# A change to a kernel

A Trainium2 kernel in Tile. Each change is traced through the code before it is run; then its result is given, and at the end why.

## The inputs

The reference program's inputs, by name, type and shape:

~~~text
x: float32 [8, 56, 56, 192]
L0_conv_p_w: float32 [576, 192]
L0_conv_p_b: float32 [576]
L0_conv_q_w: float32 [576, 192]
L0_conv_q_b: float32 [576]
L0_conv_v_w: float32 [576, 192]
L0_conv_v_b: float32 [576]
L0_conv_o_w: float32 [192, 576]
L0_conv_o_b: float32 [192]
L0_conv_slope: float32 [1, 576]
L0_conv_t1_w0: float32 [32, 1]
L0_conv_t1_b0: float32 [32]
L0_conv_t1_ws: float32 [3, 32, 32]
L0_conv_t1_bs: float32 [3, 32]
L0_conv_t1_wo: float32 [576, 32]
L0_conv_t1_bo: float32 [576]
L0_conv_t2_w0: float32 [32, 1]
L0_conv_t2_b0: float32 [32]
L0_conv_t2_ws: float32 [3, 32, 32]
L0_conv_t2_bs: float32 [3, 32]
L0_conv_t2_wo: float32 [576, 32]
L0_conv_t2_bo: float32 [576]
L1_conv_p_w: float32 [576, 192]
L1_conv_p_b: float32 [576]
L1_conv_q_w: float32 [576, 192]
L1_conv_q_b: float32 [576]
L1_conv_v_w: float32 [576, 192]
L1_conv_v_b: float32 [576]
L1_conv_o_w: float32 [192, 576]
L1_conv_o_b: float32 [192]
L1_conv_slope: float32 [1, 576]
L1_conv_t1_w0: float32 [32, 1]
L1_conv_t1_b0: float32 [32]
L1_conv_t1_ws: float32 [3, 32, 32]
L1_conv_t1_bs: float32 [3, 32]
L1_conv_t1_wo: float32 [576, 32]
L1_conv_t1_bo: float32 [576]
L1_conv_t2_w0: float32 [32, 1]
L1_conv_t2_b0: float32 [32]
L1_conv_t2_ws: float32 [3, 32, 32]
L1_conv_t2_bs: float32 [3, 32]
L1_conv_t2_wo: float32 [576, 32]
L1_conv_t2_bo: float32 [576]
L2_conv_dw_kernel: float32 [7, 7, 1, 192]
L2_conv_dw_bias: float32 [192]
L2_conv_ln_gamma: float32 [192]
L2_conv_ln_beta: float32 [192]
L2_conv_w0: float32 [192, 768]
L2_conv_b0: float32 [768]
L2_conv_w1: float32 [768, 192]
L2_conv_b1: float32 [192]
L2_conv_gamma: float32 [192]
L3_conv_Wq: float32 [192, 192]
L3_conv_Wk: float32 [192, 192]
L3_conv_Wv: float32 [192, 192]
L3_conv_Wfc: float32 [192, 192]
L3_conv_bfc: float32 [192]
L3_conv_pos_embedding: float32 [13, 13]
~~~

## The kernel

This version passes the check below. Parts that the changes do not touch are left out, as marked.

~~~python
import math
from contextlib import ExitStack
import numpy as np
import concourse.bacc as bacc
import concourse.bass as bass
import concourse.tile as tile
from concourse import mybir
from concourse.bass_utils import run_bass_kernel_spmd
from concourse.masks import make_identity
F32 = mybir.dt.float32
AF = mybir.ActivationFunctionType
ALU = mybir.AluOpType
AX = mybir.AxisListType
PSUM = bass.MemoryType.PSUM
DRAM = bass.MemoryType.DRAM
B, H, W, C = 8, 56, 56, 192
T = H * W
HALF = [slice(0, 64), slice(64, 128)]
CH = 96
TT = 448
NT = T // TT
D1 = 576
DC = 64
GN_EPS = 1e-5
def view(ap, offset, dims):
    return bass.AP(ap.tensor, ap.offset + offset, [ap.ap[0], *dims])
def chunked(ap):
    return ap.rearrange("(k p) t -> p k t", p=CH)
class Net:
    def __init__(self, ctx, tc, dram, inputs):
        self.tc, self.nc, self.dram, self.inp = tc, tc.nc, dram, inputs
        nc = self.nc
        self.const = ctx.enter_context(tc.tile_pool(name="const", bufs=1))
        self.ident = self.const.tile([128, 128], F32, name="ident")
        make_identity(nc, self.ident)
        self.pmat = self.const.tile([128, 6, 128], F32, name="pmat")
        nc.sync.dma_start(self.pmat, inputs["pmat"])
        self.gneps = self.const.tile([128, 1], F32, name="gneps")
        nc.gpsimd.memset(self.gneps, GN_EPS)
    def gn_apply(self, out, x, gn, b, k):
        self.nc.vector.tensor_scalar(
            out, x, gn[:, k, b, 0:1], gn[:, k, b, 1:2], ALU.mult, ALU.add
        )
    def pair_gn_tile(self, name):
        return self.const.tile([128, B // 2, 3, 2], F32, name=name)
    def pair_gn_finish(self, pool, st, gn, j):
        nc = self.nc
        mv = pool.tile([128, 3, 2], F32, name="gn_mv", bufs=2)
        for k in range(3):
            nc.vector.bn_aggr(mv[:, k, :], st[:, k].rearrange("p t s -> p (t s)"))
        def grouped(v):
            ps = self.bank2()[:, 0]
            for m, o, i, n in (
                (0, 0, 0, 2), (1, 0, 2, 1), (2, 1, 2, 1), (3, 2, 2, 1), (4, 2, 0, 1), (5, 2, 1, 1)
            ):
                nc.tensor.matmul(
                    ps[:, o : o + n],
                    self.pmat[:, m, :],
                    v[:, i : i + n],
                    start=m == 0,
                    stop=m == 5,
                )
            return ps[:, :3]
        mean = pool.tile([128, 3], F32, name="gn_mean", bufs=2)
        nc.vector.tensor_copy(mean, grouped(mv[:, :, 0]))
        dev = pool.tile([128, 3], F32, name="gn_dev", bufs=2)
        nc.vector.tensor_sub(dev, mv[:, :, 0], mean)
        nc.vector.tensor_mul(dev, dev, dev)
        nc.vector.tensor_add(dev, dev, mv[:, :, 1])
        std = pool.tile([128, 3], F32, name="gn_std", bufs=2)
        nc.scalar.activation(std, grouped(dev), AF.Sqrt, bias=self.gneps)
        nc.vector.reciprocal(gn[:, j, :, 0], std)
        nc.vector.scalar_tensor_tensor(
            gn[:, j, :, 1], mean, -1.0, gn[:, j, :, 0], ALU.mult, ALU.mult
        )
    def load_pair(self, to, xs, j, tok):
        self.nc.sync.dma_start(to, xs[j, :, :, tok].rearrange("k p t -> p k t"))
    def store_pair(self, xs, j, tok, of):
        self.nc.gpsimd.dma_start(xs[j, :, :, tok].rearrange("k p t -> p k t"), of)
    def store_samples(self, xs, j, tok, of):
        for s in range(2):
            self.nc.gpsimd.dma_start(xs[j + 4 * s, 0:128, tok], of[:, s, :])
            self.nc.gpsimd.dma_start(xs[j + 4 * s, 128:C, tok], of[HALF[s], 2, :])
    def decay_tables(self, L, p, tables):
        nc, inp = self.nc, self.inp
        tv = p.tile([32, 111], F32, name="tv", bufs=1)
        nc.sync.dma_start(tv, inp["tvec"])
        pows = []
        for c in range(5):
            m = min(128, D1 - 128 * c)
            sl = p.tile([128, 1], F32, name="sl")
            nc.sync.dma_start(sl[:m], inp[f"{L}_slope"][128 * c : 128 * c + m, :])
            nc.vector.tensor_scalar(sl[:m], sl[:m], 0.0, 1.0, ALU.max, ALU.min)
            nc.vector.tensor_scalar(sl[:m], sl[:m], 1.0 - 0.95, 0.95, ALU.mult, ALU.add)
            pw = p.tile([128, 64], F32, name="pw", bufs=5)
            nc.gpsimd.memset(pw[:m, 0:1], 1.0)
            n = 1
            while n < 64:
                nc.vector.tensor_scalar(
                    pw[:m, n : 2 * n], pw[:m, 0:n], sl[:m], None, ALU.mult
                )
                n *= 2
                if n < 64:
                    sq = p.tile([128, 1], F32, name="sl")
                    nc.vector.tensor_mul(sq[:m], sl[:m], sl[:m])
                    sl = sq
            pows.append(pw)
        for d in range(2):
            t = f"{L}_t{d + 1}"
            w0 = p.tile([32, 2], F32, name="w0")
            nc.sync.dma_start(w0[:, 0:1], inp[f"{t}_w0"])
            nc.sync.dma_start(w0[:, 1:2], inp[f"{t}_b0"])
            ws = p.tile([32, 3, 32], F32, name="ws")
            nc.sync.dma_start(ws, inp[f"{t}_ws"])
            bs = p.tile([32, 3], F32, name="bs")
            nc.sync.dma_start(bs, inp[f"{t}_bs"])
            wo = p.tile([32, D1], F32, name="wo")
            nc.sync.dma_start(wo, inp[f"{t}_wo"])
            bo = p.tile([128, 5], F32, name="bo")
            nc.sync.dma_start(bo, inp[f"{t}_bo"])
            h = p.tile([32, 111], F32, name="h")
            nc.vector.tensor_scalar(h, tv, w0[:, 0:1], w0[:, 1:2], ALU.mult, ALU.add)
            nc.vector.tensor_scalar(h, h, 0.0, None, ALU.max)
            for i in range(3):
                hp = self.bank2()[:32, 0, :111]
                nc.tensor.matmul(hp, ws[:, i, :], h, start=True, stop=True)
                h = p.tile([32, 111], F32, name="h")
                nc.vector.tensor_scalar(h, hp, bs[:, i : i + 1], 0.0, ALU.add, ALU.max)
            for c in range(5):
                m = min(128, D1 - 128 * c)
# ... lines 131 to 134 left out
                a = p.tile([128, 112], F32, name="a")
                nc.gpsimd.memset(a[:m, 111:112], 0.0)
                back = view(pows[c][:m], 55, [[-1, 55]])
                for lo, hi, dec in ((0, 55, back), (55, 111, pows[c][:m, 0:56])):
                    nc.vector.scalar_tensor_tensor(
                        view(a[:m], 110 - lo, [[-1, hi - lo]]),
                        ap[:m, lo:hi],
                        bo[:m, c : c + 1],
                        dec,
                        ALU.add,
                        ALU.mult,
                    )
                nc.sync.dma_start(tables[d][128 * c : 128 * c + m, :], a[:m])
    def input_stats(self, xs, gn, j0, p):
        nc = self.nc
        for j in (j0, j0 + 1):
            st = self.tp.tile([128, 3, 14, 6], F32, name="st", bufs=2)
            for t in range(NT):
                x = p.tile([128, 3, TT], F32, name="x", bufs=7)
                self.load_pair(x, xs, j, slice(t * TT, (t + 1) * TT))
                for k in range(3):
                    nc.vector.bn_stats(st[:, k, t, :], x[:, k, :])
            self.pair_gn_finish(self.tp, st[:, :, :NT], gn, j)
    def tno_qv(self, L, j0, xs, gn, qv):
        nc, p, inp = self.nc, self.tp, self.inp
        GT = 256
        wb = p.tile([128, 3, 2 * D1], F32, name="wq", bufs=1)
# ... lines 162 to 164 left out
        def load(g):
            t0, n = g * GT, min(GT, T - g * GT)
            x = p.tile([128, 2, 3, GT], F32, name="t6")
            of = xs[j0 : j0 + 2, :, :, t0 : t0 + n].rearrange("j k p t -> p (j k) t")
            nc.sync.dma_start(x[:, :, :, :n].rearrange("p j k t -> p (j k) t"), of)
            return x, t0, n
        def normalize(x, t0, n):
            for j in range(2):
                for k in range(3):
                    nc.scalar.activation(
                        x[:, j, k, :n],
                        x[:, j, k, :n],
                        AF.Identity,
                        bias=gn[:, j0 + j, k, 1:2],
                        scale=gn[:, j0 + j, k, 0:1],
                    )
        def unit(x, s, m, c0, n, z):
            pps = [(c, min(256, n - c), self.bank2()) for c in range(0, n, 256)]
            for part in range(2):
                for c, k, pp in pps:
                    for j in range(2):
                        for b in range(2):
                            rows = HALF[b] if part else slice(0, 128)
                            nc.tensor.matmul(
                                pp[:m, b, 256 * j : 256 * j + k],
                                x[rows, j, 2 if part else b, s : s + m],
                                w[rows, part, c0 + c : c0 + c + k],
                                start=part == 0 and j == 0,
                                stop=part == 1 and j == 1,
                            )
            for c, k, pp in pps:
                nc.vector.tensor_add(
                    z[:m, c : c + k, :],
                    view(pp[:m], 0, [[1, k], [256, 4]]),
                    view(bias[:m], c0 + c, [[1, k], [0, 4]]),
                )
        def multiply(m, n, z, at, c0):
            k = n // 128
            for f in stores:
                f()
            prod = p.tile([128, 4, DC * 4], F32, name="t4")
            half = z[:m, :n, :].rearrange("p (n h c) b -> p n h (c b)", h=2, c=DC)
            nc.vector.tensor_mul(prod[:m, :k], half[:, :, 0], half[:, :, 1])
            n0 = c0 // 128
            stores[:] = [
                lambda: nc.sync.dma_start(
                    qv[2 * n0 : 2 * n0 + 2 * k, at : at + m, :].rearrange("n t e -> t n e"),
                    prod[:m, :k].rearrange("p n (h e) -> p (n h) e", h=2),
                )
            ]
        stores = []
        groups = -(-T // GT)
        loaded = [load(0), load(1)]
        normalize(*loaded[0])
        late = None
        for g in range(groups):
            x, t0, n = loaded.pop(0)
            for s in range(0, n, 128):
                m = min(128, n - s)
                for c0 in range(0, 2 * D1, 512):
                    k = min(512, 2 * D1 - c0)
                    z = p.tile([128, 512, 4], F32, name="t8")
                    unit(x, s, m, c0, k, z)
                    nc.scalar.activation(z[:m, :k, :], z[:m, :k, :], AF.Silu)
                    if late is not None:
                        multiply(*late)
                    late = (m, k, z, t0 + s, c0)
                    if c0 == 0 and s == 0 and g + 2 < groups:
                        loaded.append(load(g + 2))
                    if c0 == 512 and s + 128 >= n and g + 1 < groups:
                        normalize(*loaded[0])
                    yield 5.3 * k / 512
        multiply(*late)
        stores[0]()
    def tno_toeplitz(self, j0, tables, qv, o):
        nc, p = self.nc, self.tz
        PR = H // 2
        def load(n):
            blk, d = divmod(n, 2)
            q = p.tile([128, H, 128], F32, name="q", bufs=2)
            if d == 0:
                for half, eng in ((0, nc.sync), (1, nc.scalar)):
                    of = qv[2 * blk + half, :T].rearrange("(h w) e -> w h e", w=W)
                    eng.dma_start(q[64 * half : 64 * half + W], of)
            else:
                of = qv[2 * blk : 2 * blk + 2].rearrange("n (h w) e -> (n h) (w e)", w=W)
                nc.scalar.dma_start(q.rearrange("p i e -> p (i e)"), of)
            return q
        def matrices(n):
            blk, d = divmod(n, 2)
            tab = tables[d]
            for half in range(2):
                at = tab.offset + (blk * DC + 32 * half) * 112
                src = bass.AP(tab.tensor, at, [[1, H], [112, 32], [1, H]])
                to = self.tms[n % 2][64 * half : 64 * half + H, : 32 * H]
                nc.scalar.dma_start(to.rearrange("p (c w) -> p c w", w=H), src)
        def along(n, q, ot, g):
            tm = self.tms[n % 2]
            pt = self.bank2()
            for j in range(4):
                c = 4 * g + j
                for s in range(2):
                    for r in range(2):
                        rows = slice(64 * r, 64 * r + 56)
                        nc.tensor.matmul(
                            pt[64 * s : 64 * s + 64, r, j * 112 : (j + 1) * 112],
# ... lines 271 to 279 left out
        def turned(d, ot, s, r, i0, n):
            pz = self.bank2().rearrange("p k (i q) -> p (k i) q", q=128)
            for i in range(n):
                at = (r * PR + i0 + i) * 128
                nc.tensor.transpose(pz[:, i, :120], ot[:120, at : at + 128], self.ident[:120, :120])
            if d == 0:
                to = view(s, r * T + i0 * W + 55, [[W, n], [PR * W, 2], [-1, W]])
                nc.vector.tensor_copy(to, view(pz, 0, [[128, n], [64, 2], [1, 56]]))
            else:
                to = view(s, r * T + 55 * W + i0, [[-W, H], [PR, 2], [1, n]])
                nc.vector.tensor_add(to, to, view(pz, 0, [[1, 56], [64, 2], [128, n]]))
        def store(blk, s, half):
            for b in range(4):
                part, row = divmod(blk * DC + 32 * half, 128)
                if part < 4:
                    part += b // 2 * 4
                else:
                    part, row = 8, row + b // 2 * 64
                to = o[j0 + b % 2, part, row : row + 32, :]
                nc.gpsimd.dma_start(to, s[32 * b : 32 * b + 32, half, :])
        NS = 2 * (D1 // DC)
        loaded = []
        for n in range(2):
            loaded.append(load(n))
            matrices(n)
        late = []
        for n in range(NS):
            blk, d = divmod(n, 2)
            q = loaded.pop(0)
            ot = p.tile([128, 2 * PR * 128], F32, name="ot", bufs=1)
            if d == 0:
                s = p.tile([128, 2, T], F32, name="s", bufs=1)
            for g in range(8):
                along(n, q, ot, g)
                if g % 4 == 3:
                    if g == 7 and n + 2 < NS:
                        loaded.append(load(n + 2))
                        matrices(n + 2)
                    yield 3.2
                    for f in late:
                        store(*f)
                    late = []
            for u in range(8):
                turned(d, ot, s, u // 4, u % 4 * 7, 7)
                if u % 4 == 3:
                    yield 3.2
                    for f in late:
                        store(*f)
                    late = [(blk, s, u // 4)] if d == 1 else []
        for f in late:
            store(*f)
    def tno_out(self, L, j0, xs, gn, o, ys, gn_next):
        nc, p, inp = self.nc, self.tp, self.inp
        N = 224
        wo = p.tile([128, 2 * D1 + 5 * C + 7], F32, name="wo", bufs=1)
        pw = wo[:, : 2 * D1].rearrange("p (k c) -> p k c", k=2)
        ow = wo[:, 2 * D1 : 2 * D1 + 5 * C].rearrange("p (k c) -> p k c", k=5)
        pb, ob = wo[:, 2 * D1 + 5 * C : -2], wo[:, -2:]
        for to, name in ((pw, "pw"), (ow, "ow"), (pb, "pb"), (ob, "ob")):
            nc.sync.dma_start(to, inp[f"{L}_{name}"])
        def load(j, t):
            tok = slice(t * N, (t + 1) * N)
            x6 = p.tile([128, 2, 3, N], F32, name="t6")
            self.load_pair(x6[:, 0], xs, j, tok)
            s = p.tile([128, 9, N], F32, name="t8")
            nc.sync.dma_start(s, o[j, :, :, tok].rearrange("k p t -> p k t"))
            return x6, s
        def normalize(j, x6):
            for k in range(3):
                nc.vector.tensor_scalar(
                    x6[:, 1, k, :],
                    x6[:, 0, k, :],
                    gn[:, j, k, 0:1],
                    gn[:, j, k, 1:2],
                    ALU.mult,
                    ALU.add,
                )
        def step(now, before, after):
            if now:
                xn, s = now[2][:, 1], now[3]
                gs = [self.bank2() for i in range(2)]
            if before:
                g = before[3]
            P = self.bank2()
            po2, rem = P[:, 0, 256 : 256 + N], P[:, 1, 256 : 256 + N]
            mm = nc.tensor.matmul
            if now:
                for c in range(4):
                    for b in range(2):
                        mm(
                            gs[c // 2][:, b, c % 2 * 256 : c % 2 * 256 + N],
                            pw[:, 0, 128 * c : 128 * c + 128],
                            xn[:, b],
                            start=c % 2 == 0,
                            stop=False,
                        )
            if before:
                for b in range(2):
                    for c in range(4):
                        mm(P[:, b, :N], ow[:, c, 0:128], g[:, 4 * b + c], start=c == 0, stop=False)
            if now:
                for c in range(4):
                    for b in range(2):
                        mm(
                            gs[c // 2][:, b, c % 2 * 256 : c % 2 * 256 + N],
                            pw[HALF[b], 1, 128 * c : 128 * c + 128],
                            xn[HALF[b], 2],
                            start=False,
                            stop=c % 2 == 1,
                        )
            if before:
                for b in range(2):
                    mm(P[:, b, :N], ow[HALF[b], 4, 0:128], g[HALF[b], 8], start=False, stop=b == 1 and not now)
            if now:
                for b in range(2):
                    mm(rem[HALF[b]], pw[:, 0, 512:D1], xn[:, b], start=not before, stop=False)
            if before:
                for c in range(4):
                    for b in range(2):
                        mm(po2[HALF[b]], ow[:, c, 128:C], g[:, 4 * b + c], start=False, stop=False)
            for b in range(2):
                if now:
                    mm(rem[HALF[b]], pw[HALF[b], 1, 512:D1], xn[HALF[b], 2], start=False, stop=True)
                if before:
                    e = 1 - b
                    mm(po2[HALF[e]], ow[HALF[e], 4, 128:C], g[HALF[e], 8], start=False, stop=True)
            if now:
                for i in range(2):
                    pg = p.tile([128, 2, 2, N], F32, name="t4")
                    for c in range(2):
                        nc.scalar.activation(
                            pg[:, c],
                            view(gs[i], c * 256, [[512, 2], [1, N]]),
                            AF.Silu,
                            bias=pb[:, 2 * i + c : 2 * i + c + 1],
                        )
                    to = view(s, 2 * i * N, [[N, 2], [4 * N, 2], [1, N]])
                    nc.vector.tensor_mul(to, to, pg)
            if after:
                normalize(*after)
            if before:
                j, t, x6, g, st = before
                x, y = x6[:, 0], g[:, 0:3]
                nc.vector.scalar_tensor_tensor(
                    y[:, 0:2], P[:, :, :N], ob[:, 0:1], x[:, 0:2], ALU.add, ALU.add
                )
                nc.vector.scalar_tensor_tensor(y[:, 2], po2, ob[:, 1:2], x[:, 2], ALU.add, ALU.add)
            if now:
                pg = p.tile([128, N], F32, name="t4")
                nc.scalar.activation(pg, rem, AF.Silu, bias=pb[:, 4:5])
                nc.vector.tensor_mul(s[:, 8], s[:, 8], pg)
            if before:
                for k in range(3):
                    nc.vector.bn_stats(st[:, k, t, :], y[:, k, :])
                self.store_pair(ys, j, slice(t * N, (t + 1) * N), y)
                if t == T // N - 1:
                    self.pair_gn_finish(p, st, gn_next, j)
        tiles = [(j, t) for j in (j0, j0 + 1) for t in range(T // N)]
        before = None
        ahead = load(*tiles[0])
        normalize(j0, ahead[0])
        for n, (j, t) in enumerate(tiles):
            if t == 0:
                st = p.tile([128, 3, T // N, 6], F32, name="st", bufs=2)
            now = (j, t, *ahead, st)
            after = None
            if n + 1 < len(tiles):
                ahead = load(*tiles[n + 1])
                after = tiles[n + 1][0], ahead[0]
            step(now, before, after)
            before = now
            yield 10.7
        step(None, before, None)
    def tno_layers(self, x0, x1, x2, gn):
        tc, nc = self.tc, self.nc
        LS = ("L0", "L1")
        tables = [
            [self.dram.tile([D1, 112], F32, name=f"{L}_tab{d}") for d in range(2)] for L in LS
        ]
        qvs = {
            j0: self.dram.tile([D1 // 32, 64 * W, 128], F32, name=f"qv{j0}") for j0 in (0, 2)
        }
        o = [self.dram.tile([B // 2, 9, 128, T], F32, name=f"{L}_sum") for L in LS]
        x = (x0, x1, x2)
        with ExitStack() as ctx:
            self.tp = ctx.enter_context(tc.tile_pool(name="tp", bufs=3))
            ps = ctx.enter_context(tc.tile_pool(name="tn_ps", bufs=4, space=PSUM))
            self.bank2 = lambda: ps.tile([128, 2, 512], F32, name="bank2")
            Q = lambda i, j0: self.tno_qv(LS[i], j0, x[i], gn[i], qvs[j0])
            O = lambda i, j0: self.tno_out(LS[i], j0, x[i], gn[i], o[i], x[i + 1], gn[i + 1])
            TZ = lambda i, j0: self.tno_toeplitz(j0, tables[i], qvs[j0], o[i])
            QT, OT, TT_ = 25 * 2.25 * 5.3, 28 * 10.7, 72 * 3.2
            def weave(lane, steps=None, lo=0.04, hi=0.92):
                total, done, given = sum(t for _, t in lane), 0.0, 0.0
                for gen, _ in lane:
                    for dt in gen:
                        done += dt
                        want = (done / total - lo) / (hi - lo) * TT_
                        while steps is not None and given < want:
                            more = next(steps, None)
                            if more is None:
                                break
                            given += more
                for more in steps or ():
                    pass
            with tc.tile_pool(name="tab", bufs=2) as tab:
                self.input_stats(x0, gn[0], 0, tab)
                self.decay_tables("L0", tab, tables[0])
                first = Q(0, 0)
                for n in range(20):
                    next(first)
                self.input_stats(x0, gn[0], 2, tab)
                none = tab.tile([112, 512], F32, name="none", bufs=1)
                nc.gpsimd.memset(none, 0.0)
                for qv in qvs.values():
                    to = qv[:, T:].rearrange("n (p k) e -> p n (k e)", p=112)
                    nc.gpsimd.dma_start(to, view(none, 0, [[0, D1 // 32], [1, 512]]))
                self.decay_tables("L1", tab, tables[1])
                weave([(first, QT)])
            self.tz = ctx.enter_context(tc.tile_pool(name="tz", bufs=1))
            self.tms = []
            for i in range(2):
                tm = self.tz.tile([120, 32 * H + 8], F32, name=f"tm{i}")
                nc.gpsimd.memset(tm, 0.0)
                self.tms.append(tm)
            weave([(Q(0, 2), QT)], TZ(0, 0))
            weave([(O(0, 0), OT), (Q(1, 0), QT)], TZ(0, 2))
            weave([(O(0, 2), OT), (Q(1, 2), QT)], TZ(1, 0))
            weave([(O(1, 0), OT)], TZ(1, 2))
            weave([(O(1, 2), OT)])
    def convnext(self, L, xs, gn, ys, gn_next, gnd):
        nc, tc, inp = self.nc, self.tc, self.inp
        PR = H // 2
        PO = PR + 1
        with ExitStack() as outer:
            p0 = outer.enter_context(tc.tile_pool(name="cn", bufs=1))
            one = lambda name, shape: p0.tile(shape, F32, name=name)
            w0 = one("w0", [128, 2, 768])
            nc.sync.dma_start(w0, inp[f"{L}_w0"])
            b0 = one("b0", [128, 6])
            nc.sync.dma_start(b0, inp[f"{L}_b0"])
            w1 = one("w1", [128, 6, C])
            nc.sync.dma_start(w1, inp[f"{L}_w1"].rearrange("(c p) e -> p c e", p=128))
            vec = one("vec", [128, 2, 4])
            nc.sync.dma_start(vec, inp[f"{L}_vec"])
            nc.vector.tensor_mul(vec[:, :, 3:4], vec[:, :, 3:4], vec[:, :, 2:3])
            dwb = one("dwb", [112, C])
            nc.sync.dma_start(dwb, inp[f"{L}_dwb"])
            eps = one("eps", [128, 1])
            nc.gpsimd.memset(eps, 1e-6)
            y = one("y", [112, PO, 2, 2 * C])
            def conv(j0):
                with tc.tile_pool(name="cv", bufs=2) as p, tc.tile_pool(
                    name="cv_ps", bufs=2, space=PSUM
                ) as ps:
                    def tokens(part):
                        n = 1 if part else 2
                        xts = [p.tile([112, PO, DC, 4], F32, name="xt") for i in range(n)]
                        for xt in xts:
                            nc.gpsimd.memset(xt[:, 0], 0.0)
                        for t in range(NT):
                            tok = slice(t * TT, (t + 1) * TT)
                            x = p.tile([128, 4, TT], F32, name="x")
                            for j in range(2):
                                for s in range(2):
                                    if part and s == 0:
                                        nc.sync.dma_start(x[:, j, :], xs[j0 + j, 2, :, tok])
                                    elif not part:
                                        nc.sync.dma_start(x[:, 2 * j + s, :], xs[j0 + j, s, :, tok])
                            for i in range(2 * n):
                                j, k = (i, 2) if part else (i // 2, i % 2)
                                nc.scalar.activation(
                                    x[:, i, :],
                                    x[:, i, :],
                                    AF.Identity,
                                    bias=gn[:, j0 + j, k, 1:2],
                                    scale=gn[:, j0 + j, k, 0:1],
                                )
                            for i in range(0, 4, 2):
                                pt = ps.tile([112, 2, 512], F32, name="pt")
                                for r in range(2):
                                    for k in range(2 * n):
# ... lines 562 to 565 left out
                                        )
                                for k, xt in enumerate(xts):
                                    to = xt[:, 4 * t + i + 1 : 4 * t + i + 3]
                                    of = view(pt, 64 * k, [[512, 2], [1, DC], [64 * n, 4]])
                                    if k:
                                        nc.scalar.copy(to, of)
                                    else:
                                        nc.vector.tensor_copy(to, of)
                        return xts
                    def block(c0, xt):
                        for g in range(0, DC, 8):
                            pc = ps.tile([112, 8, 128], F32, name="pc")
                            for i in range(8):
                                c = c0 + g + i
                                if i % 4 == 0:
                                    cm = p.tile([128, 4, 4, 112], F32, name="cm", bufs=4)
                                    nc.sync.dma_start(
                                        cm.rearrange("p c k w -> p (c k w)"), inp[f"{L}_cm"][c // 4]
                                    )
                                for n, k in enumerate((1, 2, 0, 3)):
                                    m0, m1 = 2 if k == 0 else 0, min(PO, PR + 2 - k)
                                    nc.tensor.matmul(
                                        pc[:, i, 4 * m0 : 4 * m1],
                                        cm[:112, i % 4, k, :],
                                        xt[:, m0 - 1 + k : m1 - 1 + k, g + i, :],
                                        start=n == 0 and i % 4 == 0,
                                        stop=n == 3 and i % 4 == 3,
                                    )
                            c = c0 + g
                            gap, at = (64, c) if c >= 128 else (256, c)
                            nc.vector.tensor_add(
                                view(y, at, [[2 * C, 2 * PO], [gap, 2], [1, 8]]),
# ... lines 598 to 605 left out
            def mlp(j0):
                with tc.tile_pool(name="ml", bufs=2) as p, tc.tile_pool(
                    name="ml_ps", bufs=1, space=PSUM
                ) as ps:
                    self.bank2 = lambda: ps.tile([128, TT], F32, name="pp", bufs=4)[:, None, :]
                    mv = p.tile([112, PO, 4, 2], F32, name="mv", bufs=1)
                    rstd = p.tile([112, PO, 4], F32, name="rstd", bufs=1)
                    ych = y.rearrange("p m j c -> p m (j c)")
                    def stats(m0, m1):
                        for m in range(m0, m1):
                            for b in range(4):
                                st = p.tile([112, 6], F32, name="ln_st", bufs=4)
                                nc.vector.bn_stats(st, ych[:, m, b * C : (b + 1) * C])
                                nc.vector.bn_aggr(mv[:, m, b, :], st)
                        nc.scalar.activation(
                            rstd[:, m0:m1, :], mv[:, m0:m1, :, 1], AF.Sqrt, bias=eps[:112]
                        )
                        nc.vector.reciprocal(rstd[:, m0:m1, :], rstd[:, m0:m1, :])
                    def normalize(m):
                        for b in range(4):
                            v = ych[:, m, b * C : (b + 1) * C]
                            nc.vector.tensor_scalar(
                                v, v, mv[:, m, b, 0:1], rstd[:, m, b : b + 1], ALU.subtract, ALU.mult
                            )
                    def channels(t, j):
                        z = p.tile([128, 3, TT], F32, name="z")
                        for k in range(3):
                            pz = ps.tile([128, 512], F32, name="pz")
                            at = slice(128 * k, 128 * k + 128)
                            for i in range(4):
                                nc.tensor.transpose(
                                    pz[:, i * 112 : (i + 1) * 112], y[:, 4 * t + i, j, at], self.ident[:112, :112]
                                )
                            lo = 0 if t else W
                            bs = dict(bias=vec[:, k % 2 if k < 2 else 0, 1:2], scale=vec[:, k % 2 if k < 2 else 0, 0:1])
                            nc.scalar.activation(z[:, k, lo:], pz[:, lo:TT], AF.Identity, **bs)
                            if t == 0:
                                pz = ps.tile([128, 512], F32, name="pz")
                                nc.tensor.transpose(pz[:, :112], y[:, PR, j, at], self.ident[:112, :112])
                                nc.scalar.activation(z[:, k, :W], pz[:, :W], AF.Identity, **bs)
                        return z
                    Z = (0, 2, 1)
                    def expand(t, j, z):
                        h = p.tile([128, 2, 6, TT], F32, name="h")
                        for n in range(3):
                            flip = n % 2
                            cs = (2 * n, 2 * n + 1)
                            phs = {(c, s): ps.tile([128, TT], F32, name="pp", bufs=4) for c in cs for s in range(2)}
                            for part in (1, 0) if flip else (0, 1):
                                for c in cs:
                                    for s in range(2):
                                        rows = HALF[s] if part else slice(0, 128)
                                        nc.tensor.matmul(
                                            phs[c, s],
                                            w0[rows, part, 128 * c : 128 * c + 128],
                                            z[rows, Z[2 if part else s], :],
                                            start=part == flip,
                                            stop=part != flip,
                                        )
                            for c in cs:
                                for s in range(2):
                                    nc.scalar.activation(h[:, s, c, :], phs[c, s], AF.Gelu, bias=b0[:, c : c + 1])
                        return h
                    def pieces(t):
                        return [(0, (8 * t - 1) * W, TT)] if t else [(0, 55 * W, W), (W, 0, TT - W)]
                    def contract(t, j, h, st):
                        x = p.tile([128, 3, TT], F32, name="x")
                        for to, at, n in pieces(t):
                            self.load_pair(x[:, :, to : to + n], xs, j, slice(at, at + n))
                        po = [ps.tile([128, TT], F32, name=f"po{k}") for k in range(3)]
                        for s in range(2):
# ... lines 677 to 685 left out
                        o = p.tile([128, 3, TT], F32, name="o")
# ... lines 687 to 692 left out
                        for k in range(3):
                            nc.vector.bn_stats(st[:, k, t, :], o[:, k, :])
                        for of, at, n in pieces(t):
                            self.store_samples(ys, j, slice(at, at + n), o[:, :, of : of + n])
                        if t == NT - 1:
                            self.pair_gn_finish(p, st, gn_next, j)
                            for s in range(2):
                                at = (j + 4 * s) * C
# ... lines 701 to 704 left out
                    sts = [p.tile([128, 3, NT, 6], F32, name=f"st{j}", bufs=1) for j in range(2)]
                    pending = None
                    for t in range(NT):
                        for m in ([PR] if t == 0 else []) + list(range(4 * t, 4 * t + 4)):
                            normalize(m)
                        for j in range(2):
                            z = channels(t, j)
                            now = (t, j0 + j, expand(t, j, z), sts[j])
                            if t == 0 and j == 0:
                                stats(8, PR)
                            if pending is not None:
                                contract(*pending)
                            pending = now
                    contract(*pending)
            for j0 in range(0, B // 2, 2):
                conv(j0)
                mlp(j0)
    def attention(self, L, xs, gnd, ys, vd):
        nc, tc, inp = self.nc, self.tc, self.inp
        HT = T // 8
        ST = HT // 4
        HR = HT * 6
        WR = 49
        NG = 3
        with tc.tile_pool(name="at", bufs=2) as p, tc.tile_pool(
            name="at_ps", bufs=4, space=PSUM
        ) as ps:
            one = lambda name, shape: p.tile(shape, F32, name=name, bufs=1)
            bank2 = lambda: ps.tile([128, 2, 512], F32, name="bank2")
            gn = one("gn", [CH, 2, B, 2])
            for b in range(B):
                nc.sync.dma_start(gn[:, :, b, :], chunked(gnd[b * C : (b + 1) * C, :]))
            ws = []
            for n in ("Wq", "Wk", "Wv"):
                w = one(n, [CH, 2, C])
                nc.sync.dma_start(w, chunked(inp[f"{L}_{n}"]))
                ws.append(w)
            wfc = one("wfc", [128, 6, C])
            for i in range(4):
# ... lines 744 to 754 left out
            NE = 5
            ering = []
            for i in range(NE):
                e = one(f"e{i}", [128, 2, 8, 64])
                nc.gpsimd.memset(e, 0.0)
                ering.append(e)
            count = [0]
            def project(b, hh):
                raw = p.tile([CH, 2, 4, 7, W], F32, name="raw", bufs=3)
                for i in range(4):
                    r = 14 * i + 7 * hh + 3
                    for a, n in ((0, 7),) if r + 7 <= H else ((0, H - r), (H - r, 7 - H + r)):
                        at = (r + a) % H * W
                        nc.sync.dma_start(
                            raw[:, :, i, a : a + n, :].rearrange("p k h w -> p k (h w)"),
                            chunked(xs[b])[:, :, at : at + n * W],
                        )
                xr = p.tile([CH, 2, 4 * 7, W], F32, name="xr", bufs=1)
                rw = raw.rearrange("p k i h w -> p k (i h) w")
                for k in range(2):
                    for c, n, c2 in ((3, 53, 0), (0, 3, 53)):
                        to, of = xr[:, k, :, c2 : c2 + n], rw[:, k, :, c : c + n]
                        if k == 0:
                            self.gn_apply(to, of, gn, b, k)
                        else:
                            nc.scalar.activation(
# ... lines 781 to 784 left out
                v = p.tile([128, 4, 24, 32], F32, name="v", bufs=2)
                for i in range(4):
# ... lines 787 to 796 left out
                    vs = p.tile([ST, 2, 2 * C], F32, name="vs", bufs=3)
# ... lines 798 to 812 left out
                for m in range(2):
                    yield
                    f = p.tile([128, HR + 16], F32, name=f"f{m}", bufs=2)
# ... lines 816 to 839 left out
            def scores(hh, g, i, qf, kf):
# ... lines 841 to 866 left out
                mx = p.tile([128, 16], F32, name="mx", bufs=6)
# ... lines 868 to 870 left out
                sm = p.tile([128, 16], F32, name="sm", bufs=6)
# ... lines 872 to 875 left out
            def weighted(g, es, v, ot):
                po = bank2()
                for i in range(2):
# ... lines 879 to 886 left out
                    et = p.tile([113, 8, 113], F32, name="et", bufs=3)
# ... lines 888 to 910 left out
            def out(b, hh, raw, ot):
# ... lines 912 to 931 left out
                for i in range(4):
                    r = 14 * i + 7 * hh + 3
                    for a, n in ((0, 7),) if r + 7 <= H else ((0, H - r), (H - r, 7 - H + r)):
# ... lines 935 to 938 left out
                        )
            def step(gen):
                try:
                    next(gen)
                except StopIteration as end:
                    return end.value
                return None
# ... lines 946 to 951 left out
            for n, (b, hh) in enumerate(units):
# ... lines 953 to 955 left out
                ot = p.tile([128, HR], F32, name="ot")
# ... lines 957 to 972 left out
def acts(dram, name, shape=(C, T)):
    return [dram.tile(list(shape), F32, name=f"{name}_{b}") for b in range(B)]
def _col5(v):
    return np.concatenate([v, np.zeros(64, v.dtype)]).reshape(5, 128).T
def pairs(x):
    a, b = x[: B // 2], x[B // 2 :]
    return np.stack([a[:, :128], b[:, :128], np.concatenate([a[:, 128:], b[:, 128:]], 1)], 1)
# ... lines 980 to 1005 left out
    at = np.arange(W)
# ... lines 1007 to 1023 left out
def attention_arrays(L, g):
    a = {f"{L}_{n}": g(n) for n in ("Wq", "Wk", "Wv", "Wfc")}
    a[f"{L}_bfc"] = g("bfc").reshape(2, CH).T
    at = np.arange(49)
    by = at[None] // 7 - at[:, None] // 7 + 6, at[None] % 7 - at[:, None] % 7 + 6
    pos = np.zeros((128, 49), np.float32)
    pos[0:49] = pos[64:113] = g("pos_embedding")[by]
    a[f"{L}_pos"] = pos
    return a
def masks():
    off = np.float32(-1e30)
    at = np.arange(49)
    parted = lambda late: np.where(late[:, None] == late[None], np.float32(0.0), off)
    lower, right = parted(at // 7 >= 4), parted(at % 7 >= 4)
    m = np.zeros((128, 3, 8, 49), np.float32)
    m[0:49, 1, 7] = right
    m[64:113, 2] = lower[:, None]
    return m
# ... lines 1042 to 1044 left out
    at = np.arange(128)
# ... lines 1046 to 1056 left out
def kernel(**inputs):
# ... lines 1058 to 1069 left out
    inp = {
        n[3:]: nc.dram_tensor(n, a.shape, F32, kind="ExternalInput").ap() for n, a in arrays.items()
    }
    out = nc.dram_tensor("out", (B, C, T), F32, kind="ExternalOutput").ap()
    with tile.TileContext(nc) as tc, ExitStack() as ctx:
        dram = ctx.enter_context(tc.tile_pool(name="dram", bufs=1, space=DRAM))
        net = Net(ctx, tc, dram, inp)
        gn = [net.pair_gn_tile(f"gn{i}") for i in range(4)]
        gnd = dram.tile([B * C, 2], F32, name="gnd")
        x0 = inp["x"]
        x1, x2 = (dram.tile([B // 2, 3, 128, T], F32, name=f"x{i}") for i in (1, 2))
        x3 = dram.tile([B, C, T], F32, name="x3")
# ... lines 1082 to 1089 left out
~~~

## The check

Each version is built for the chip and then run in the instruction-level simulator with its race detector on. The run must end, and the outputs must be finite and agree with the reference within bounds. A version can fail by a data race, a semaphore race, a deadlock, NaN or inf, wrong values, a read of memory that it has not written, or a refusal by the build. The simulator fills memory that was never written with NaN and refuses most reads of bytes that still belong to an earlier tile. Tile gives a tile its slot at its first write; tiles of one tag take their slots in the order in which the code first writes them, while other ready work may be reordered; a deadlock over slots is found when the kernel is built. The race detector takes semaphore waits and drains, with what follows from them, as order. Queue order serves between TensorE's matmuls and transposes, except in the row-tile case below; on another engine it does not order a compute instruction's write after an earlier compute instruction's read, whatever the distance. It also counts as data races, when nothing orders them, two engines on one PSUM bank and 32-partition quadrant, reads included; two matmuls from different row tiles of one tiling mode into one bank and quadrant; and two Pool instructions in which different Q7 cores both read or both write the same 16 partitions, the cores being counted from each operand's start partition. A wait on an engine's compute instruction covers its earlier compute instructions. Most reads of SBUF or PSUM bytes last written under another tensor's name are refused, padding included.

## Change 1, to the kernel above

~~~diff
--- before.py
+++ after.py
@@ -214,7 +214,9 @@
             ]
         stores = []
         groups = -(-T // GT)
-        loaded = [load(0), load(1)]
+        loaded = [load(0)]
+        yield 0.0
+        loaded.append(load(1))
         normalize(*loaded[0])
         late = None
         for g in range(groups):
@@ -337,26 +339,24 @@
         pb, ob = wo[:, 2 * D1 + 5 * C : -2], wo[:, -2:]
         for to, name in ((pw, "pw"), (ow, "ow"), (pb, "pb"), (ob, "ob")):
             nc.sync.dma_start(to, inp[f"{L}_{name}"])
-        def load(j, t):
-            tok = slice(t * N, (t + 1) * N)
-            x6 = p.tile([128, 2, 3, N], F32, name="t6")
-            self.load_pair(x6[:, 0], xs, j, tok)
+        def load_x(j, t):
+            x = p.tile([128, 3, 2 * N], F32, name="t6")
+            self.load_pair(x, xs, j, slice(t * N, (t + 2) * N))
+            return x
+        def load_s(j, t):
             s = p.tile([128, 9, N], F32, name="t8")
-            nc.sync.dma_start(s, o[j, :, :, tok].rearrange("k p t -> p k t"))
-            return x6, s
-        def normalize(j, x6):
+            nc.sync.dma_start(s, o[j, :, :, t * N : (t + 1) * N].rearrange("k p t -> p k t"))
+            return s
+        def normalize(j, x):
+            xn = p.tile([128, 3, N], F32, name="t4")
             for k in range(3):
                 nc.vector.tensor_scalar(
-                    x6[:, 1, k, :],
-                    x6[:, 0, k, :],
-                    gn[:, j, k, 0:1],
-                    gn[:, j, k, 1:2],
-                    ALU.mult,
-                    ALU.add,
+                    xn[:, k, :], x[:, k, :], gn[:, j, k, 0:1], gn[:, j, k, 1:2], ALU.mult, ALU.add
                 )
+            return xn
         def step(now, before, after):
             if now:
-                xn, s = now[2][:, 1], now[3]
+                xn, s = now[5], now[3]
                 gs = [self.bank2() for i in range(2)]
             if before:
                 g = before[3]
@@ -415,11 +415,10 @@
                         )
                     to = view(s, 2 * i * N, [[N, 2], [4 * N, 2], [1, N]])
                     nc.vector.tensor_mul(to, to, pg)
-            if after:
-                normalize(*after)
+            xn = normalize(*after) if after else None
             if before:
-                j, t, x6, g, st = before
-                x, y = x6[:, 0], g[:, 0:3]
+                j, t, x, g, st, _ = before
+                y = g[:, 0:3]
                 nc.vector.scalar_tensor_tensor(
                     y[:, 0:2], P[:, :, :N], ob[:, 0:1], x[:, 0:2], ALU.add, ALU.add
                 )
@@ -434,19 +433,28 @@
                 self.store_pair(ys, j, slice(t * N, (t + 1) * N), y)
                 if t == T // N - 1:
                     self.pair_gn_finish(p, st, gn_next, j)
+            return xn
         tiles = [(j, t) for j in (j0, j0 + 1) for t in range(T // N)]
         before = None
-        ahead = load(*tiles[0])
-        normalize(j0, ahead[0])
+        x2 = load_x(*tiles[0])
+        s = load_s(*tiles[0])
+        yield 0.0
+        xn = normalize(j0, x2[:, :, :N])
         for n, (j, t) in enumerate(tiles):
             if t == 0:
                 st = p.tile([128, 3, T // N, 6], F32, name="st", bufs=2)
-            now = (j, t, *ahead, st)
+            x = x2[:, :, t % 2 * N : t % 2 * N + N]
+            now = (j, t, x, s, st, xn)
             after = None
             if n + 1 < len(tiles):
-                ahead = load(*tiles[n + 1])
-                after = tiles[n + 1][0], ahead[0]
-            step(now, before, after)
+                if t % 2 == 0 and n + 2 < len(tiles):
+                    x2_next = load_x(*tiles[n + 2])
+                s = load_s(*tiles[n + 1])
+                if t % 2:
+                    x2 = x2_next
+                at = (t + 1) % 2 * N
+                after = tiles[n + 1][0], x2[:, :, at : at + N]
+            xn = step(now, before, after)
             before = now
             yield 10.7
         step(None, before, None)
@@ -469,11 +477,19 @@
             O = lambda i, j0: self.tno_out(LS[i], j0, x[i], gn[i], o[i], x[i + 1], gn[i + 1])
             TZ = lambda i, j0: self.tno_toeplitz(j0, tables[i], qvs[j0], o[i])
             QT, OT, TT_ = 25 * 2.25 * 5.3, 28 * 10.7, 72 * 3.2
-            def weave(lane, steps=None, lo=0.04, hi=0.92):
+            def weave(lane, steps=None, after=None, lo=0.04, hi=0.92):
+                lane = [*lane, *([(after, 0)] if after else [])]
                 total, done, given = sum(t for _, t in lane), 0.0, 0.0
-                for gen, _ in lane:
+                for n, (gen, t) in enumerate(lane[: -1 if after else None]):
+                    end = done + 0.9 * t
                     for dt in gen:
                         done += dt
+                        if done > end and n + 1 < len(lane):
+                            if n + 2 == len(lane) and after:
+                                for more in steps or ():
+                                    pass
+                            next(lane[n + 1][0])
+                            end = math.inf
                         want = (done / total - lo) / (hi - lo) * TT_
                         while steps is not None and given < want:
                             more = next(steps, None)
@@ -495,18 +511,17 @@
                     to = qv[:, T:].rearrange("n (p k) e -> p n (k e)", p=112)
                     nc.gpsimd.dma_start(to, view(none, 0, [[0, D1 // 32], [1, 512]]))
                 self.decay_tables("L1", tab, tables[1])
-                weave([(first, QT)])
+                lanes = [[(first, QT)], [(Q(0, 2), QT)], [(O(0, 0), OT), (Q(1, 0), QT)]]
+                lanes += [[(O(0, 2), OT), (Q(1, 2), QT)], [(O(1, 0), OT)], [(O(1, 2), OT)]]
+                weave(lanes[0], after=lanes[1][0][0])
             self.tz = ctx.enter_context(tc.tile_pool(name="tz", bufs=1))
             self.tms = []
             for i in range(2):
                 tm = self.tz.tile([120, 32 * H + 8], F32, name=f"tm{i}")
                 nc.gpsimd.memset(tm, 0.0)
                 self.tms.append(tm)
-            weave([(Q(0, 2), QT)], TZ(0, 0))
-            weave([(O(0, 0), OT), (Q(1, 0), QT)], TZ(0, 2))
-            weave([(O(0, 2), OT), (Q(1, 2), QT)], TZ(1, 0))
-            weave([(O(1, 0), OT)], TZ(1, 2))
-            weave([(O(1, 2), OT)])
+            for n, tz in enumerate((TZ(0, 0), TZ(0, 2), TZ(1, 0), TZ(1, 2), None)):
+                weave(lanes[n + 1], tz, lanes[n + 2][0][0] if tz else None)
     def convnext(self, L, xs, gn, ys, gn_next, gnd):
         nc, tc, inp = self.nc, self.tc, self.inp
         PR = H // 2
~~~

### Trace

1. The diff, in order.
- `tno_qv`: `load(0)` (tag t6), then `yield 0.0`, then `load(1)`. The wq loads stand before the yield.
- `tno_out` loads: t6 becomes x of [128, 3, 448], two tiles per load. t8 keeps s of [128, 9, 224]. The normalized x moves to a new tile of tag t4, [128, 3, 224].
- `step`: takes xn from `now[5]`, returns the next xn, and unpacks six values from `before`.
- Tile loop: loads x a pair ahead and s one ahead, with `yield 0.0` before the first normalize.
- `weave`: at 90% of a lane entry it calls `next` on the following generator. Before the outside `after` one it drains `steps`.
- The calls: a list of six lanes and a loop over TZ.

2. Sizes. Tag t6 holds 2*3*256 = 1536 floats in Q and 3*448 = 1344 in O. Tag t4 holds 4*256 = 1024 in Q, against 672 for xn. Tag t8 stays at 2048. No tag grows. Space closes.

3. Is each x slice the right one?
- n=0, t=0: `x2_next` is tile 2 (tokens 448 to 895). `x` is half 0, and `after` gets `x2[:, :, N:2N]`, tile 1.
- n=1, t=1: `x` is taken from the old x2, half 1. Then `x2 = x2_next`, `at` = 0, tile 2.
- n=12, t=12: `tiles[14]` is (j0+1, 0), so the new pair starts the other j. T // N is 14, even, so no pair crosses a row.
- n=13: x is half 1 of tiles 12 and 13, then x2 becomes the pair of tiles 14 and 15.
- n=26: n+2 = 28 is not below 28, so no x pair is loaded; `after` is half 1 of the pair (26, 27).
- n=27: `after` is None and nothing new is read.

All 28 tiles match.

4. `step` with its names. `now` is (j, t, x, s, st, xn), so `now[3]` is s and `now[5]` is xn. `before[3]` is g. The matmuls that read xn come before `xn = normalize(*after) if after else None`, so rebinding the local does no harm. With `now` None, xn is assigned there before `return xn`. The operands `xn[:, b]` and `xn[HALF[b], 2]` have the old partitions and unit step. `x[:, 0:2]` is [128, 2, 224] with row step 448, a legal Vector pattern. The adds read one PSUM operand and one SBUF tensor. The bytes agree in value with before.

5. Tag t4, three slots. First writes run xn(n), pgrem(n-1), pg0(n), pg1(n), xn(n+1), pgrem(n). Can pg1(n) starve? At pg0(n) the holders are xn(n), pgrem(n-1) and pg0(n). pgrem(n-1) is freed by a multiply of the earlier step, and xn(n) by matmuls that wait on no pg of step n. pg0 and pg1 are freed by their multiplies; xn(n+1) and pgrem(n) follow. Every release hangs on work coded before the request.

At a change from Q to O, the last prod is freed by `stores[0]()`, and O writes no t4 before its `yield 0.0`. Closed.

6. Tag t6 in O: at even n the pairs are (n-2, n-1), (n, n+1) and the load of (n+2, n+3). The oldest is last read in step n as `before`. Three slots hold three pairs, and the pair before those was last read in step n-2. It fits exactly.

7. When does `weave` fire? QT is 25*2.25*5.3 = 298.1, and 0.9 of it is 268.3. Lane 0: `first` has had 20 `next` calls, one of them now the 0.0 yield, so 19 real units worth 76.9 are gone. Only 221.3 is left, so `done > end` never holds. Q(0,2) is not begun there and starts in the next weave with its 0.0 yield. `after` is never called, which is harmless: no second wq tile overlaps the first.

8. Q at 90%: 22 token tiles are 262.35, plus 10.6 gives 272.95, so it fires after the second piece of token tile 22, in group 11. Group 12 was loaded at g=10. t6 holds groups 11 and 12, and O's pair takes the third slot. Q asks for no more t6.

Tag t8: O's s occupies one slot and Q alternates on two. z(k+2) needs z(k) released by `multiply(*late)`, coded before it. No cycle.

9. O at 90%: 0.9*28 = 25.2, so it fires after n=25. Stores have been coded for tiles 0 to 24. Q(1,0) loads tokens 0 to 255 of both j of x1, which are tiles 0, 1, 14 and 15. All are written. The slots of t6 are pairs (24,25), (26,27) and the new one. Its `load(1)` comes after O has ended, and so does normalize, which reads gn[1] after `pair_gn_finish` for both j. Is the last written token range read too early? `load(1)` onward is coded after `step(None, before, None)`. Closed. Lane 3 is the same with j 2 and 3.

10. Does O's early `load_s` read o before it is written? In lane 1, n+2 equals len(lane) = 2, so TZ(0,0) is drained, including its final `store` calls, before `next(O(0,0))`. In lane 2 the length is 3: at n=0 only Q(1,0) is begun, at n=1 TZ(0,2) is drained and O(0,2) begun. Lane 3 drains TZ(1,0) before O(1,0). Lane 4 drains TZ(1,2) before O(1,2). Afterwards `next(steps, None)` gives None and breaks. The o reads are in order. The qv reuse: TZ(0,2) has read qv2 before lane 3's Q(1,2) writes it, and TZ(0,0) has read qv0 before lane 2. No bank2 tile is held across a yield in the printed lines, so draining cannot strand PSUM.

11. Tag wo has bufs=1. In lane 4 O(1,2) is begun after n=25 of O(1,0), whose steps 26, 27 and the last still read the old wo. Do the new weight DMAs then close a cycle? They wait for the old wo's release, hence for the rest of O(1,0). That rest needs `load_s` of tile 27, coded later on the same sync queue. In this pool the slot order binds only tiles of one tag, and other ready work may pass, so this load may be placed ahead of the blocked DMA.

s25 is released by step 26, which needs s26 and the pairs (24,25) and (26,27), all loaded. Then s27 loads, steps 27 and 28 run, wo is released, and the new weights load. O(1,2)'s first matmuls come after. The t6 holders are (24,25), (26,27) and new (0,1); the rest of O(1,0) asks for none. No slot cycle.

12. The remaining lane boundaries have no wo or wq overlap: the earlier O is finished before the next O is begun, and likewise for wq. The `st` tag has two slots, and its first write stays in step order. The hidden lines of `tno_qv` (162 to 164) and of `tno_toeplitz` are left out; nothing printed depends on more from them.

13. Weighing. Indices, names, DRAM order and the t4, t6 and t8 slots close. The riskiest new access is the weight load of O(1,2) into the single wo slot while O(1,0) still reads it; it closes because no other-tag request of O(1,0) waits on it. What is left is doubt about how the scheduler treats that blocked DMA, a deadlock if anything. The forecast is a pass.

Verdict before the run: it passes the check (chance of passing: 83 in 100).

### Result

The version passed the check.

## Why change 1 passed

A near version produced NaN or inf:

~~~text
NonfiniteError: L0_sum_91 has 28672 nan elements, 11.11111111111111%
~~~

From that version to this one:

~~~diff
--- before.py
+++ after.py
@@ -486,4 +486,7 @@
                         done += dt
                         if done > end and n + 1 < len(lane):
+                            if n + 2 == len(lane) and after:
+                                for more in steps or ():
+                                    pass
                             next(lane[n + 1][0])
                             end = math.inf
~~~

The early start is most easily broken where O's first `load_s` reads `o` while the Toeplitz generator still owes stores. What holds it is `for more in steps or (): pass` placed before `next(lane[n + 1][0])`.

The near version lacks exactly those lines. In the lane of Q(0,2), `end` is 268.3, and the crossing comes at 272.95. At the previous value, 267.65, `want` was about 224.6, so 71 yields of 3.2 (227.2) had been taken out of 72. The 71st is the one after u = 3 of the last n. Block 8's half 0 is queued in `late` only after that yield, and half 1 later still, so no store of block 8 had been coded. Block 8 starts at channel 512, giving part 4, which `store` turns into part 8 for all four b, 128 partitions in all.

The read is [128, 9, 224]. One missing part is 128 * 224 = 28672 elements, one ninth, 11.11%, as the message says of `L0_sum_91`. The message does not name the lane; O(0,0) is likely.

The rule comes from the code and the message: a read coded ahead of its writer gets no dependency on it, and unwritten DRAM holds NaN.

On a chip. No chip run of this version is shown, and a pass in the simulator leaves that open.

The trace in hindsight. The forecast was right. Step 10 decided it: it found that `n + 2 == len(lane)` is true in each lane that ends before an O, and that TZ is drained with its final `store` calls before O's first `load_s`.

Recounted: 76.9 and 221.3 in step 7, 262.35 and 272.95 in step 8, 26 yields (278.2 against 269.6) in step 9, and the 28 tiles of step 3.

Step 11 rested partly on a guess about how the scheduler passes over the weight DMA blocked on the single `wo` slot; the passing build settles that there is no slot deadlock. Step 12 named the lines left out of `tno_qv` and `tno_toeplitz`.

To carry over. When a generator is started early so that its first loads are prefetched, list every DRAM tensor those loads read and check that the producer's last store to the part they read, including stores deferred in a `late` list, is already coded at that point.
